# A change to a kernel

A Trainium2 kernel in raw Bass. Each change is traced through the code before it is run; then its result is given, and at the end why.

## The inputs

From the reference program:

~~~python
kernel_name = 'mk_xattn_ffn_d1_seqx_r8_9e6e47'
~~~

The reference program's inputs, by name, type and shape:

~~~text
x: float32 [16, 128, 256]
fside_S2_0: float32 [128]
ctx_2048: float32 [16, 128, 256]
L0_xattn_k: float32 [16, 256]
L0_ffn_Wg: float32 [16, 256]
L0_ffn_W1: float32 [16, 176, 256]
L0_ffn_W3: float32 [16, 176, 256]
L0_ffn_W2: float32 [16, 256, 176]
L0_ffn_Ws1: float32 [352, 256]
L0_ffn_Ws3: float32 [352, 256]
L0_ffn_Ws2: float32 [256, 352]
~~~

## The kernel

This version passes the check below. Parts that the changes do not touch are left out, as marked.

~~~python
from contextlib import ExitStack
import numpy as np
import concourse.bass as bass
from concourse import mybir
ALU = mybir.AluOpType
ACT = mybir.ActivationFunctionType
AX_X = mybir.AxisListType.X
F32 = mybir.dt.float32
BF16 = mybir.dt.bfloat16
I32 = mybir.dt.int32
U32 = mybir.dt.uint32
P = 128
B, D, L = 16, 128, 256
H, C = 16, 8
HH = H // 2
UNITS = B * D // P
LB = L // P
KV = HH * P
EPS = 1e-5
E, TOPK, G = 16, 4, 4
GE = E // G
TOP_G = 2
INTER = 176
HI = INTER // 2
NSH = 2
TOK = B * D
REGION = TOK + P
TILES = TOK * TOPK // P + E
ROW = L + 2 * E
SW = NSH * INTER
CHUNKS = tuple((c, min(P, SW - c)) for c in range(0, SW, P))
GT = 4
GROUPS = UNITS // GT
TB = GT
BATCHES = UNITS // TB
ROUTE0 = 6
# ... lines 37 to 45 stand in the diff
    with ExitStack() as ctx:
        def sb(name, shape, dt=F32):
            return ctx.enter_context(nc.sbuf_tensor(name, shape, dt))
        def sem(name):
            return ctx.enter_context(nc.semaphore(name))
        heads_ps = [ctx.enter_context(nc.psum_tensor(f"heads{i}", [P, 1024], F32)) for i in range(2)]
        bank = [heads_ps[i // 2][:, i % 2 * 512:(i % 2 + 1) * 512] for i in range(4)]
        bank += [ctx.enter_context(nc.psum_tensor(f"bank{i}", [P, 512], F32)) for i in range(4, 8)]
        w13 = sb("w13", [P, E, LB, 2 * INTER])
        ws13 = sb("ws13", [P, LB, 2, SW])
# ... lines 56 to 59 left out
        ctx_rep = sb("ctx_rep", [P, 2, HH, L])
        kv = sb("kv", [P, 2, LB, KV])
        prod = sb("prod", [P, 2, HH // 2, L])
        ctx_n = sb("ctx_n", [P, 2, L])
        ctx_tr = sb("ctx_tr", [P, 2, LB, P])
        v = sb("v", [P, 2, L])
        vc = sb("vc", [P, 2, L])
        skip = sb("skip", [P, 2, L])
        spread = sb("spread", [P, L])
        resid = sb("resid", [P, UNITS, L])
        rows = sb("rows", [P, UNITS, ROW])
        xn_tr_all = sb("xn_tr_all", [P, UNITS, LB, P])
# ... lines 72 to 76 left out
        ident = sb("ident", [P, P])
# ... lines 78 to 81 left out
        before = sb("before", [P, P], BF16)
# ... lines 83 to 88 left out
        io_t = sb("io_t", [1, TILES])
        pad_row = sb("pad_row", [P, 2, ROW])
        top8 = sb("top8", [P, UNITS, 8])
        top_i = sb("top_i", [P, UNITS, 8], U32)
# ... lines 93 to 99 stand in the diff
        wide_rep = ctx_rep[:].rearrange("p q h l -> p (q h l)")
        NE = TB * E
        SMALL = 192
        ROUTING = 18 * NE + SMALL
        tmp = [late[:, 0:ROUTING], late[:, ROUTING:2 * ROUTING], late[:, 0:ROUTING], wide_rep[:, 0:ROUTING]]
        wide_m = kv_flat[0:1, 2048:2048 + TILES * E].rearrange("p (t e) -> p t e", e=E)
        meta = kv_flat[0:1, 2048 + TILES * E:2048 + TILES * (E + 6)].rearrange("p (i t) -> p i t", i=6)
# ... lines 107 to 111 left out
        xg = [carve(ROW) for _ in range(DEPTH)]
        x_tr = [carve(L).rearrange("p (b n) -> p b n", b=LB) for _ in range(2)]
        act1 = [carve(INTER) for _ in range(2)]
        hid = [carve(INTER) for _ in range(2)]
        hid_tr = [carve(2 * P)[0:HI, :].rearrange("p (b n) -> p b n", b=2) for _ in range(2)]
        y_sb = [carve(L) for _ in range(DEPTH)]
        picked = carve(2 * DEPTH).rearrange("p (b i) -> p b i", i=2)
        act_s = [kv_flat[:, 3 * GT * P:4 * GT * P], prod[:, 0, 0:2, :].rearrange("p h l -> p (h l)")]
# ... lines 120 to 134 stand in the diff
        tr_ps = bank[6][:, 0:L].rearrange("p (b n) -> p b n", b=LB)
        xn_ps = bank[7][:, 0:L].rearrange("p (b n) -> p b n", b=LB)
        logit_ps = bank[7][:, 256:256 + E]
        rank_ps = [bank[i][:, at:at + NE].rearrange("p (t e) -> p t e", e=E) for i, at in
                   ((5, 256), (5, 256), (6, 0), (6, NE))]
        count_ps = bank[6][:, 256:256 + UNITS * E].rearrange("p (t e) -> p t e", e=E)
        up_ps = [bank[i][:, 0:2 * INTER] for i in (0, 1)]
        ht_ps = [bank[i][0:HI, 0:2 * P].rearrange("p (b n) -> p b n", b=2) for i in (2, 3)]
        dn_ps = [bank[i][:, 0:L] for i in (4, 5)]
        xt_ps = [bank[i][:, 0:L].rearrange("p (b n) -> p b n", b=LB) for i in (6, 7)]
        wait_taken = sem("wait_taken")
        toep_in = [sem(f"toep_in{n}") for n in range(4)]
        bias_in, wg_in, wsh_in, w_in = sem("bias_in"), sem("wg_in"), sem("wsh_in"), sem("w_in")
        x_in = [sem(f"x_in{n}") for n in range(5)]
        ctr_in, cn_in, cr_in = ([sem(f"{n}{q}") for q in range(2)] for n in ("ctx_tr_in", "ctx_n_in", "ctx_rep_in"))
        const = sem("const")
        skipw_ready, sums_ready = sem("skipw_ready"), sem("sums_ready")
        m1, q1, e1, p1, b1 = sem("mean1"), sem("square1"), sem("vareps1"), sem("rstd1"), sem("shift1")
        v_ready, vc_ready, vt_ps = sem("v_ready"), sem("vc_ready"), sem("vt_ps")
        kv_ready = sem("kv_ready")
        conv_done, prod_ready, even_done, sum_done = sem("conv_done"), sem("prod_ready"), sem("even_done"), sem("sum_done")
        g_done, skip_ready, xa_ready, resid_ready = sem("g_done"), sem("skip_ready"), sem("xa_ready"), sem("resid_ready")
        m2, q2, e2, p2, b2 = sem("mean2"), sem("square2"), sem("vareps2"), sem("rstd2"), sem("shift2")
        row_ready, xt_done, xnt_all = sem("row_ready"), sem("xt_done"), sem("xnt_all")
        logits_done, logits_ready = sem("logits_done"), sem("logits_ready")
        r = sem("route_step")
        counted, pad_ready = sem("counted"), sem("pad_ready")
        mx_sub, exp_done, sel_ready, rank_done, slots_ready, map_ready = (
            sem("mx_sub"), sem("exp_done"), sem("sel_ready"), sem("rank_done"), sem("slots_ready"), sem("map_ready"))
        scattered, padded = sem("scattered"), sem("padded")
        s_up, s_silu, s_hid, s_down = sem("shared_up"), sem("shared_silu"), sem("shared_hid"), sem("shared_down")
        rows_in = [sem(f"rows_in{b}") for b in range(DEPTH)]
        xtr_ps, xtr_ready, up_done, silu_done, hid_ready, ht_done, htr_ready, dn_done = (
# ... lines 168 to 178 stand in the diff
            part = v[:, q, :]
            return bass.AP(part.tensor, part.offset + P - 1, [list(part.ap[0]), [P, LB], [-1, P]])
        def at_least(eng, s, n):
            if isinstance(n, int) and n <= 0:
                return
            eng.wait_ge(s, n)
        def part(eng):
            eng.sem_inc(wait_taken, 1)
# ... lines 187 to 199 stand in the diff
            def load_x(lo, hi, landed):
                sp.dma_start(resid[:, lo:hi, :], x_d[lo:hi].rearrange("u p l -> p u l")).then_inc(landed, 16)
            def load_tr(u):
                if u >= 2:
                    sp.wait_ge(kv_ready, u - 1)
                sp.dma_start(ctx_tr[:, u % 2, :, :].rearrange("p b n -> p (b n)"), ctxt_d[u]).then_inc(ctr_in[u % 2], 16)
            def load_n(u):
# ... lines 207 to 209 left out
                sp.dma_start(ctx_n[:, u % 2, :], ctx_d[u]).then_inc(cn_in[u % 2], 16)
            def load_rep(u):
                if u >= 2:
                    sp.wait_ge(prod_ready, (u - 1) * 2)
                src = ctxr_d[u].unsqueeze(1).to_broadcast([2 * C, C, HH * L])
                sp.dma_start(ctx_rep[:, u % 2, :, :].rearrange("p h l -> p (h l)"), src).then_inc(cr_in[u % 2], 16)
            def load_expert(e, landed):
                sp.dma_start(w13[:, bass.ds(e, 1), :, :].rearrange("p a b n -> p (a b n)"),
                             w13_d[:, bass.ds(e, 1), :, :].rearrange("p a b n -> p (a b n)")).then_inc(landed, 16)
                sp.dma_start(w2[:, bass.ds(e, 1), :, :].rearrange("p a b n -> p (a b n)"),
                             w2_d[:, bass.ds(e, 1), :, :].rearrange("p a b n -> p (a b n)")).then_inc(landed, 16)
# ... lines 221 to 236 left out
            for u in range(2, UNITS):
# ... lines 238 to 242 left out
                elif u == 12:
                    sp.dma_start(ws13[:], ws13_d).then_inc(wsh_in, 16)
# ... lines 245 to 250 left out
            with sp.Fori(E - LATE, E) as e:
                load_expert(e, w_in)
            sp.wait_ge(pad_ready, 1)
            with sp.Fori(0, E) as e:
                at = sp.value_load(pad_at[0:1, bass.ds(e, 1)], min_val=0, max_val=E * REGION)
                sp.dma_start(rows_d[bass.ds(at, P)], pad_row[:, 0, :]).then_inc(padded, 16)
            sp.dma_start(rows_d[E * REGION:E * REGION + P], pad_row[:, 1, :]).then_inc(padded, 16)
            sp.wait_ge(map_ready, 1)
# ... lines 259 to 294 stand in the diff
                nc.scalar.activation(spread[:], x, ACT.Identity, scale=-1.0 / L, accum_out=ln[:, u, 0:1]).then_inc(m, 1)
                act.wait_ge(m, u + 1)
                nc.scalar.activation(spread[:], x, ACT.Square, bias=ln[:, u, 0:1], accum_out=ln[:, u, 1:2]
                                     ).then_inc(sq, 1)
                act.wait_ge(sq, u + 1)
                nc.scalar.activation(ln[:, u, 2:3], ln[:, u, 1:2], ACT.Identity, scale=1.0 / L, bias=eps[:]
# ... lines 301 to 307 left out
            def shift1(u):
                act.wait_ge(p1, u + 1)
                nc.scalar.activation(ln1[:, u, 4:5], ln1[:, u, 0:1], ACT.Identity, scale=ln1[:, u, 3:4]).then_inc(b1, 1)
            def shift2(u):
                act.wait_ge(p2, u + 1)
                nc.scalar.activation(ln2[:, u, 4:5], ln2[:, u, 0:1], ACT.Identity, scale=ln2[:, u, 3:4]).then_inc(b2, 1)
            def norm1(u):
# ... lines 315 to 318 left out
                nc.scalar.activation(v_forward(u % 2), resid[:, u, :].rearrange("p (b n) -> p b n", b=LB), ACT.Identity,
                                     bias=ln1[:, u, 4:5], scale=ln1[:, u, 3:4]).then_inc(v_ready, 1)
            def norm2(u):
                act.wait_ge(b2, u + 1)
                nc.scalar.activation(rows[:, u, 0:L], resid[:, u, :], ACT.Identity,
                                     bias=ln2[:, u, 4:5], scale=ln2[:, u, 3:4]).then_inc(row_ready, 1)
            def copy_xn(u):
                act.wait_ge(xt_done, u + 1)
                nc.scalar.activation(xn_tr_all[:, u, :, :], xn_ps, ACT.Copy).then_inc(xnt_all, 1)
            def copy_logits(u):
                act.wait_ge(logits_done, u + 1)
                nc.scalar.activation(logits[:, u, :], logit_ps, ACT.Copy).then_inc(logits_ready, 1)
# ... lines 331 to 356 left out
            def src_tr(w, p):
                if not (isinstance(w, int) and w < 2):
                    act.wait_ge(up_done, w - 1)
                act.wait_ge(xtr_ps, w + 1)
                nc.scalar.activation(x_tr[p], xt_ps[p], ACT.Copy).then_inc(xtr_ready, 1)
            def silu(w, p):
                act.wait_ge(up_done, w + 1)
                if not (isinstance(w, int) and w < 2):
                    act.wait_ge(hid_ready, w - 1)
                nc.scalar.activation(act1[p], up_ps[p][:, 0:INTER], ACT.Silu).then_inc(silu_done, 1)
            def store_y(t, p, b, before):
                act.wait_ge(dn_done, t + 1)
                at_least(act, y_sent[b], before * 16)
                nc.scalar.activation(y_sb[b], dn_ps[p], ACT.Copy).then_inc(y_ready, 1)
            def silu_shared(s):
                rows_c = CHUNKS[s % len(CHUNKS)][1]
# ... lines 373 to 375 left out
                nc.scalar.activation(act_s[s % 2][0:rows_c, :], bank[2 * (s % 2)][0:rows_c, :], ACT.Silu
# ... lines 377 to 392 left out
            nc.scalar.preload_act_table(ACT.Silu)
            for s in range(3, GROUPS * len(CHUNKS)):
                silu_shared(s)
            src_tr(0, 0)
# ... lines 397 to 412 stand in the diff
            def done(ins):
                n[0] += 1
                ins.then_inc(const, 1)
                pool.wait_ge(const, n[0])
            done(nc.gpsimd.memset(neg_half[:], -0.5))
            done(nc.gpsimd.memset(eps[:], EPS))
            done(nc.gpsimd.memset(ident[:], 0.0))
            done(nc.gpsimd.affine_select(out=ident[:], in_=ident[:], compare_op=ALU.not_equal, fill=1.0, base=0,
# ... lines 421 to 447 left out
            def scatter(u, choices):
                pool.wait_ge(slots_ready, u // TB + 1)
                pool.wait_ge(row_ready, u + 1)
                for k in choices:
                    pool.indirect_dma_start(
                        rows_d, bass.IndirectOffsetOnAxis(ap=slot_i[:, u, k:k + 1].bitcast(U32), axis=0),
                        rows[:, u, :], None).then_inc(scattered, 16)
# ... lines 455 to 489 left out
            x_work(UNITS - 1)
            rstd2(UNITS - 1)
            for u in range(UNITS - ROUTE0 - TB, UNITS):
# ... lines 493 to 506 stand in the diff
                dve.wait_ge(ctr_in[u % 2], 16 * (u // 2 + 1))
                dve.wait_ge(vt_ps, u + 1)
                if u >= 2:
                    dve.wait_ge(conv_done, 2 * (u - 1))
                nc.vector.tensor_tensor(
                    kv[:, u % 2, :, :].rearrange("p b (g i j) -> p (b g) i j", i=C, j=C),
                    tr_ps.rearrange("p b (g i) -> p (b g) i", i=C).unsqueeze(3).to_broadcast([P, LB * 2 * HH, C, C]),
                    ctx_tr[:, u % 2, :, :].rearrange("p b (g j) -> p (b g) j", j=C).unsqueeze(2)
                    .to_broadcast([P, LB * 2 * HH, C, C]), ALU.mult).then_inc(kv_ready, 1)
            def product(u, par):
# ... lines 517 to 521 left out
                nc.vector.tensor_tensor(prod[:, par, :, :], y_ps[par], ctx_rep[:, u % 2, par::2, :],
                                        ALU.mult).then_inc(prod_ready, 1)
            def add_x(u):
                dve.wait_ge(sum_done, u + 1)
                nc.vector.tensor_tensor(resid[:, u, :], o_ps, resid[:, u, :], ALU.add).then_inc(xa_ready, 1)
            def skip_term(u):
# ... lines 528 to 530 left out
                nc.vector.tensor_tensor(skip[:, u % 2, :], g_ps, ctx_n[:, u % 2, :], ALU.mult).then_inc(skip_ready, 1)
# ... lines 532 to 538 left out
            def then(ins):
                n[0] += 1
                ins.then_inc(r, 1)
                dve.wait_ge(r, n[0])
            def flat(b, i):
                return tmp[b][:, i * NE:(i + 1) * NE]
            def te(b, i):
                return flat(b, i).rearrange("p (t e) -> p t e", e=E)
            def tgg(b, i):
                return flat(b, i).rearrange("p (t g o) -> p t g o", g=G, o=G)
            def small(b, at, width):
                return tmp[b][:, 10 * NE + at:10 * NE + at + width]
            def onehot(b):
                return tmp[b][:, 10 * NE + SMALL:14 * NE + SMALL].rearrange("p (t k e) -> p t k e", t=TB, k=TOPK)
            def wide(b):
                return tmp[b][:, 14 * NE + SMALL:18 * NE + SMALL]
            def tiles_of(b):
                return slice(b * TB, (b + 1) * TB)
            def less_max(b):
                lg = logits[:, tiles_of(b), :]
                mx = small(b, 0, TB)
                dve.wait_ge(logits_ready, (b + 1) * TB)
# ... lines 561 to 582 left out
            def keep_groups(b):
                rank, top = small(b, 64, TB * G), small(b, 96, TB * G)
# ... lines 585 to 590 left out
            def choose(b):
                for t in range(TB):
                    last = nc.vector.max(top8[:, b * TB + t, :], te(b, 5)[:, t, :])
                then(last)
                for t in range(TB):
                    last = nc.vector.max_index(top_i[:, b * TB + t, :], top8[:, b * TB + t, :], te(b, 5)[:, t, :])
                then(last)
            def choices(b):
                idx_f = small(b, 128, TB * TOPK).rearrange("p (t k) -> p t k", k=TOPK)
                then(nc.vector.tensor_copy(idx_f, top_i[:, tiles_of(b), 0:TOPK]))
                then(nc.vector.tensor_tensor(onehot(b), idx_f.unsqueeze(3).to_broadcast([P, TB, TOPK, E]),
                                             io_e[:].unsqueeze(1).unsqueeze(1).to_broadcast([P, TB, TOPK, E]),
                                             ALU.is_equal))
            def marks(b):
                then(nc.vector.tensor_tensor(te(b, 4), onehot(b)[:, :, 0, :], onehot(b)[:, :, 1, :], ALU.add))
                then(nc.vector.tensor_tensor(te(b, 6), onehot(b)[:, :, 2, :], onehot(b)[:, :, 3, :], ALU.add))
                then(nc.vector.tensor_tensor(te(b, 7), te(b, 4), te(b, 6), ALU.add))
                nc.vector.tensor_copy(sel_bf[:, tiles_of(b), :], te(b, 7)).then_inc(sel_ready, 1)
# ... lines 609 to 617 stand in the diff
            def slot_of_expert(b):
                dve.wait_ge(rank_done, b + 1)
                then(nc.vector.tensor_tensor(te(b, 2), rank_ps[b],
                                             io_reg[:].unsqueeze(1).to_broadcast([P, TB, E]), ALU.add))
            def slots(b):
                wv = wide(b).rearrange("p (t k e) -> p t k e", k=TOPK, e=E)
                then(nc.vector.tensor_tensor(wv, onehot(b), te(b, 2).unsqueeze(2).to_broadcast([P, TB, TOPK, E]),
                                             ALU.mult))
# ... lines 626 to 630 left out
            upto = [meta[:, 1, 0:E], meta[:, 1, E:2 * E]]
            def rows_per_expert():
                dve.wait_ge(counted, 1)
                then(nc.vector.tensor_reduce(cnt, count_ps[0:1].rearrange("p t e -> p e t"), AX_X, ALU.add))
                nc.vector.tensor_tensor(pad_at[:], cnt, io_reg[0:1, :], ALU.add).then_inc(pad_ready, 1)
# ... lines 636 to 651 left out
            def tiles_before():
                then(nc.vector.tensor_tensor(wide_m, wide_m, tiles_e.unsqueeze(1).to_broadcast([1, TILES, E]),
                                             ALU.mult))
            def count_before():
                then(nc.vector.tensor_reduce(meta[:, 3, :], wide_m, AX_X, ALU.add))
            def first_rows():
                then(nc.vector.tensor_tensor(meta[:, 4, :], io_t[:], meta[:, 3, :], ALU.subtract))
                then(nc.vector.tensor_scalar(meta[:, 5, :], meta[:, 2, :], float(REGION), None, ALU.mult))
# ... lines 660 to 671 stand in the diff
                                                    ALU.add, ALU.mult))
                nc.vector.tensor_tensor(tile_e[:], meta[:, 3, :], meta[:, 2, :], ALU.add).then_inc(map_ready, 1)
            for u in range(UNITS):
                b, stage = (u - ROUTE0) // TB, (u - ROUTE0) % TB
# ... lines 676 to 705 left out
            def hidden(t, p, b):
                dve.wait_ge(silu_done, t + 1)
                if not (isinstance(t, int) and t < 2):
                    dve.wait_ge(ht_done, t - 1)
                dve.wait_ge(taken, t + 1)
                nc.vector.scalar_tensor_tensor(hid[p], act1[p], picked[:, b, 0:1], up_ps[p][:, INTER:],
                                               ALU.mult, ALU.mult).then_inc(hid_ready, 1)
            def copy_h(w, p):
                dve.wait_ge(ht_done, w + 1)
                if not (isinstance(w, int) and w < 2):
                    dve.wait_ge(dn_done, w - 1)
                nc.vector.tensor_copy(hid_tr[p], ht_ps[p]).then_inc(htr_ready, 1)
            def hidden_shared(s):
# ... lines 719 to 722 left out
                    dve.wait_ge(s_down, GT * (g - 1))
                nc.vector.tensor_tensor(hid_s[g % 2][0:rows_c, c, :], act_s[s % 2][0:rows_c, :],
                                        bank[2 * (s % 2) + 1][0:rows_c, :], ALU.mult).then_inc(s_hid, 1)
            def add_z(u):
# ... lines 727 to 738 stand in the diff
                nc.vector.tensor_copy(picked[:, b, :].unsqueeze(2),
                                      src[:, L:].rearrange("p (i e) -> p i e", e=E)[:, :, bass.ds(e, 1)]
                                      ).then_inc(taken, 1)
            def place(t, b, before):
                at_least(dve, y_sent[b], before * 16)
                nc.vector.tensor_copy(dest_i[b][:, 0:1], picked[:, b, 1:2]).then_inc(dest_ready, 1)
# ... lines 745 to 787 left out
            add_z(9)
            tiles_before()
            count_before()
            hidden_shared(10)
# ... lines 792 to 798 stand in the diff
            add_z(13)
            add_z(14)
            add_z(15)
            def routed_step(t, b, before):
                take(t, b, before)
                if not (isinstance(t, int) and t == 0):
# ... lines 805 to 822 stand in the diff
                pe.wait_ge(v_ready, u + 1)
                if u >= 1:
                    pe.wait_ge(kv_ready, u)
                for blk in range(LB):
                    last = nc.tensor.transpose(tr_ps[:, blk, :], v[:, u % 2, blk * P:(blk + 1) * P], ident[:])
                last.then_inc(vt_ps, 1)
            def convolve(u, par):
# ... lines 830 to 837 left out
                for i in range(HH // 2):
# ... lines 839 to 841 left out
                    last = nc.tensor.matmul(y_ps[par][:, i, P:], kv[:, q, 1, h * P:(h + 1) * P],
                                            toep[:, q * HH + h, 0:P], start=False, stop=True)
                last.then_inc(conv_done, 1)
            def sums(u, par):
# ... lines 846 to 850 left out
                for c in range(4):
                    last = nc.tensor.matmul(bank[4][32 * c:32 * c + 32, 0:L], sum_i[:, par, :],
                                            prod[:, par, c, :], start=par == 0, stop=par == 1)
                last.then_inc(sum_done if par else even_done, 1)
# ... lines 855 to 861 left out
            def transpose_xn(u):
# ... lines 863 to 866 left out
                for blk in range(LB):
                    last = nc.tensor.transpose(xn_ps[:, blk, :], rows[:, u, blk * P:(blk + 1) * P], ident[:])
                last.then_inc(xt_done, 1)
            def router(u):
# ... lines 871 to 873 left out
                for blk in range(LB):
                    last = nc.tensor.matmul(logit_ps, xn_tr_all[:, u, blk, :], wg[:, blk, :],
                                            start=blk == 0, stop=blk == LB - 1)
                last.then_inc(logits_done, 1)
            def ranks(b):
                lo, hi = b * TB, (b + 1) * TB
                pe.wait_ge(sel_ready, b + 1)
                if b < 2:
                    pe.wait_ge(skip_ready, ROUTE0 + TB * b + 3)
# ... lines 883 to 885 left out
                for t in range(hi - 1):
                    to = max(t + 1, lo)
                    last = nc.tensor.matmul(rank_ps[b][:, to - lo:, :], ones[:],
                                            sel_bf[:, t:t + 1, :].to_broadcast([P, hi - to, E]),
                                            start=False, stop=t == hi - 2)
                last.then_inc(rank_done, 1)
# ... lines 892 to 908 left out
                if u >= 2:
                    router(u - 2)
            expert_of = [pe.alloc_register(f"expert_of{b}") for b in range(DEPTH)]
            def up(t, p, b):
                pe.reg_load(expert_of[b], tile_e[0:1, bass.ds(t, 1)])
                e = pe.snap(expert_of[b], min_val=0, max_val=E - 1)
                if not (isinstance(t, int) and t < 2):
                    pe.wait_ge(hid_ready, t - 1)
                pe.wait_ge(xtr_ready, t + 1)
                for blk in range(LB):
                    last = nc.tensor.matmul(up_ps[p], x_tr[p][:, blk, :],
                                            w13[:, bass.ds(e, 1), blk, :].rearrange("p a n -> p (a n)"),
                                            start=blk == 0, stop=blk == LB - 1)
                last.then_inc(up_done, 1)
            def turn_h(w, p):
                pe.wait_ge(hid_ready, w + 1)
                if not (isinstance(w, int) and w < 2):
                    pe.wait_ge(htr_ready, w - 1)
                for c in range(2):
# ... lines 928 to 936 stand in the diff
                if not (isinstance(t, int) and t < 2):
                    pe.wait_ge(xtr_ready, t - 1)
                for blk in range(LB):
                    last = nc.tensor.transpose(xt_ps[p][:, blk, :], src[:, blk * P:(blk + 1) * P], ident[:])
                last.then_inc(xtr_ps, 1)
            def up_shared(s):
# ... lines 943 to 947 left out
                for w in range(2):
                    for blk in range(LB):
                        last = nc.tensor.matmul(
# ... lines 951 to 953 left out
                last.then_inc(s_up, 1)
            def down_shared(u):
# ... lines 956 to 959 left out
                for c, (_, rows_c) in enumerate(CHUNKS):
                    last = nc.tensor.matmul(dn_ps[u % 2], hid_s[g % 2][0:rows_c, c, i * P:(i + 1) * P],
                                            ws2[0:rows_c, c, :], start=c == 0, stop=c == len(CHUNKS) - 1)
                last.then_inc(s_down, 1)
            def down(t, p, b):
                e = pe.snap(expert_of[b], min_val=0, max_val=E - 1)
                if not (isinstance(t, int) and t < 2):
                    pe.wait_ge(y_ready, t - 1)
                pe.wait_ge(htr_ready, t + 1)
                for c in range(2):
                    last = nc.tensor.matmul(dn_ps[p], hid_tr[p][:, c, :],
                                            w2[:, bass.ds(e, 1), c, :].rearrange("p a n -> p (a n)"),
                                            start=c == 0, stop=c == 1)
                last.then_inc(dn_done, 1)
            sums(UNITS - 1, 0)
# ... lines 975 to 1003 left out
            for _ in range(KEEP_WARM):
                nc.tensor.transpose(xt_ps[1][:, 0, :], ident[:], ident[:])
            turn_x(0, 0, 0, 0)
            pe.wait_ge(z_added, UNITS)
            def routed_step(t, b, before):
                p = b % 2
# ... lines 1010 to 1033 stand in the diff
    from concourse.bass_utils import run_bass_kernel_spmd
    def tiles(a):
        a = np.asarray(a).reshape(B // 2, 2, 2, HH, C, L).transpose(0, 2, 3, 1, 4, 5)
        return a.reshape(UNITS, P, L)
    ctx_u = tiles(ctx_2048)
    ctx_g = np.asarray(ctx_2048).reshape(B // 2, 2, 2, HH, C, L).transpose(0, 2, 1, 4, 3, 5)
    up_w = np.concatenate([np.asarray(L0_ffn_W1), np.asarray(L0_ffn_W3)], axis=1)
# ... lines 1041 to 1063 left out
~~~

## The check

Each version is built for the chip and then run in the instruction-level simulator with its race detector on. The run must end, and the outputs must be finite and agree with the reference within bounds. A version can fail by a data race, a semaphore race, a deadlock, NaN or inf, wrong values, a read of memory that it has not written, or a refusal by the build. The simulator fills memory that was never written with NaN and refuses most reads of bytes that still belong to an earlier tile.

## Change 1, to the kernel above

~~~diff
--- before.py
+++ after.py
@@ -37,9 +37,11 @@
 KEEP_WARM = 16
 WARM_UP = 40
 LATE = 4
-PAIRS = (0, 3, 6, 9, 12)
-SINGLES = (2, 5, 8, 11, 14, 15)
 DEPTH = 4
+LIVE = TILES - 1
+RINGED = 64
+LAST = LIVE - RINGED
+PARTS = UNITS // 2
 def build(nc, x_d, ctx_d, ctxt_d, ctxr_d, toep_d, bias_d, wg_d, w13_d, w2_d, ws13_d, ws2_d, out_d):
     rows_d = nc.dram_tensor("rows_scratch", ((E + 1) * REGION, ROW), F32, kind="Internal").ap()
     y_d = nc.dram_tensor("y_scratch", (TOPK * TOK + 2 * E * P, L), F32, kind="Internal").ap()
@@ -93,7 +95,7 @@
         sel_bf = sb("sel_bf", [P, UNITS, E], BF16)
         slot_i = sb("slot_i", [P, UNITS, TOPK], I32)
         tile_e = sb("tile_e", [1, TILES], I32)
-        tile_row = sb("tile_row", [1, TILES + DEPTH], I32)
+        tile_row = sb("tile_row", [1, TILES + TOPK * DEPTH], I32)
         pad_at = sb("pad_at", [1, E], I32)
         kv_flat = kv[:].rearrange("p q b n -> p (q b n)")
         late = w13[:, E - LATE:E, :, :].rearrange("p e b n -> p (e b n)")
@@ -120,15 +122,16 @@
         hid_s = [mem.rearrange("p (c n) -> p c n", c=len(CHUNKS))
                  for mem in (wide_rep[:, 2560:2560 + 3 * GT * P], kv_flat[:, 0:3 * GT * P])]
         dest_i = [sb(f"dest_i{i}", [P, 1], I32) for i in range(DEPTH)]
-        def fin_in_memory(mem, at, n):
-            return mem[:, at:at + n * TOPK * L].rearrange("p (u k l) -> p u k l", u=n, k=TOPK)
-        rep_mem, tr_mem = ctx_rep[:].rearrange("p q h l -> p (q h l)"), xn_tr_all[:].rearrange("p u b n -> p (u b n)")
-        prod_mem, rows_mem = prod[:].rearrange("p g h l -> p (g h l)"), rows[:].rearrange("p u r -> p (u r)")
-        fin2 = [fin_in_memory(mem, at * 2 * TOPK * L, 2)
-                for mem, at in ((rep_mem, 0), (rep_mem, 1), (tr_mem, 0), (tr_mem, 1), (kv_flat, 0))]
-        fin1 = [fin_in_memory(mem, at, 1)[:, 0]
-                for mem, at in ((kv_flat, 2 * TOPK * L), (kv_flat, 3 * TOPK * L), (prod_mem, 0), (prod_mem, TOPK * L),
-                                (rows_mem, DEPTH * ROW), (rows_mem, DEPTH * ROW + TOPK * L))]
+        picked_last = sb("picked_last", [P, LAST, 2])
+        dest_last = sb("dest_last", [P, LAST], I32)
+        up_sb = [skip[:, i, 0:INTER] for i in range(2)]
+        def parts(*mems):
+            return [mem[:, at:at + 2 * L].rearrange("p (u l) -> p u l", u=2)
+                    for mem, n in mems for at in range(0, n * 2 * L, 2 * L)]
+        slot_parts = [parts((wide_rep, PARTS)), parts((xn_tr_all[:].rearrange("p u b n -> p (u b n)"), PARTS)),
+                      parts((kv_flat, PARTS)),
+                      parts((prod[:].rearrange("p g h l -> p (g h l)"), 4), (ws13[:].rearrange("p b w n -> p (b w n)"), 2),
+                            (ctx_n[:].rearrange("p q l -> p (q l)"), 1), (ctx_tr[:].rearrange("p q b n -> p (q b n)"), 1))]
         y_ps = [mem[:, :].rearrange("p (h l) -> p h l", l=L) for mem in heads_ps]
         o_ps = bank[4][:, 0:L]
         g_ps = bank[5][:, 0:L]
@@ -168,11 +171,11 @@
             sem("xtr_ps"), sem("xtr_ready"), sem("up_done"), sem("silu_done"), sem("hid_ready"), sem("ht_done"),
             sem("htr_ready"), sem("dn_done"))
         taken, dest_ready, z_added, y_ready = sem("taken"), sem("dest_ready"), sem("z_added"), sem("y_ready")
-        tail_in = [sem(f"tail_in{b}") for b in range(DEPTH)]
+        last_in, last_taken, last_dest, up_copied = sem("last_in"), sem("last_taken"), sem("last_dest"), sem("up_copied")
         y_sent = [sem(f"y_sent{b}") for b in range(DEPTH)]
-        pair_in, single_in = ([sem(f"{n}_in{i}") for i in range(len(which))]
-                              for n, which in (("pair", PAIRS), ("single", SINGLES)))
-        fa, fb, fo, sum_ps, sum_out = sem("fin_a"), sem("fin_b"), sem("fin_o"), sem("sum_ps"), sem("sum_out")
+        slot_in = [sem(f"slot_in{s}") for s in range(TOPK - 1)]
+        part_in = [sem(f"part_in{i}") for i in range(PARTS)]
+        added, finished = sem("added"), sem("finished")
         out_sent = sem("out_sent")
         block = ctx.enter_context(nc.Block())
         def v_forward(q):
@@ -187,13 +190,11 @@
         def routed(eng, step):
             for t in range(2 * DEPTH):
                 step(t, t % DEPTH, t // DEPTH)
-            with eng.Fori(2, TILES // DEPTH - 1) as it:
+            with eng.Fori(2, RINGED // DEPTH) as it:
                 for b in range(DEPTH):
                     step(it * DEPTH + b, b, it)
-            for b in range(DEPTH):
-                step(TILES - DEPTH + b, b, TILES // DEPTH - 1)
-        def tail_tile(t):
-            return isinstance(t, int) and t > TILES - DEPTH
+        def is_last(t):
+            return isinstance(t, int) and t >= RINGED
         C_IDENT, C_SUM, C_BLOCKS, C_ALL = 4, 5, 8, 19
         @block.sync
         def _(sp):
@@ -259,36 +260,39 @@
             sp.wait_ge(padded, 16 * (E + 1))
             sp.wait_ge(scattered, 16 * UNITS * TOPK)
             def gather(t, b, before):
-                if tail_tile(t):
-                    at = sp.value_load(tile_row[0:1, t:t + 1], min_val=0, max_val=E * REGION)
-                    sp.dma_start(rows[:, b, :], rows_d[bass.ds(at, P)]).then_inc(tail_in[b], 16)
-                    return
                 if not (isinstance(t, int) and t < DEPTH):
                     sp.wait_ge(xtr_ps, t - (DEPTH - 1))
                     sp.wait_ge(taken, t - (DEPTH - 1))
                 at = sp.value_load(tile_row[0:1, bass.ds(t, 1)], min_val=0, max_val=E * REGION)
                 sp.dma_start(xg[b], rows_d[bass.ds(at, P)]).then_inc(rows_in[b], 16)
-            routed(sp, gather)
-            sends = [sp.value_load(tile_row[0:1, TILES + b:TILES + b + 1], min_val=16 * (TOPK * UNITS // DEPTH),
-                                   max_val=16 * (TILES // DEPTH)) for b in range(DEPTH)]
+            def gather_last(j):
+                at = sp.value_load(tile_row[0:1, bass.ds(j + RINGED, 1)], min_val=0, max_val=E * REGION)
+                sp.dma_start(rows[:, bass.ds(j, 1), :].rearrange("p a r -> p (a r)"), rows_d[bass.ds(at, P)]
+                             ).then_inc(last_in, 16)
+            for t in range(2 * DEPTH):
+                gather(t, t % DEPTH, t // DEPTH)
+            gather_last(LAST - 1)
+            with sp.Fori(2, RINGED // DEPTH) as it:
+                for b in range(DEPTH):
+                    gather(it * DEPTH + b, b, it)
+                gather_last(it - 2)
+            y_v = y_d[0:TOPK * TOK].rearrange("(k u p) l -> k p u l", k=TOPK, p=P)
+            for k in range(TOPK):
+                sends = [sp.value_load(tile_row[0:1, TILES + k * DEPTH + b:TILES + k * DEPTH + b + 1],
+                                       min_val=16 * (UNITS // DEPTH) * (k + 1), max_val=16 * (TILES // DEPTH))
+                         for b in range(DEPTH)]
+                for b in range(DEPTH):
+                    sp.wait_ge(y_sent[b], sends[b])
+                for i in range(PARTS):
+                    landed = part_in[i] if k == TOPK - 1 else slot_in[k]
+                    sp.dma_start(slot_parts[k][i], y_v[k, :, 2 * i:2 * i + 2, :]).then_inc(landed, 16)
+            for i in range(PARTS):
+                sp.wait_ge(finished, i + 1)
+                sp.dma_start(out_d[2 * i:2 * i + 2].rearrange("u p l -> p u l"), resid[:, 2 * i:2 * i + 2, :]
+                             ).then_inc(out_sent, 16)
+            sp.wait_ge(out_sent, 16 * PARTS)
             for b in range(DEPTH):
-                sp.wait_ge(y_sent[b], sends[b])
-            y_v = y_d[0:TOPK * TOK].rearrange("(k n) l -> n k l", k=TOPK)
-            for i, u in enumerate(SINGLES):
-                if i < len(PAIRS):
-                    for w in range(2):
-                        sp.dma_start(fin2[i][:, w], y_v[(PAIRS[i] + w) * P:(PAIRS[i] + w + 1) * P]).then_inc(pair_in[i], 16)
-                sp.dma_start(fin1[i], y_v[u * P:(u + 1) * P]).then_inc(single_in[i], 16)
-            for i, u in enumerate(SINGLES):
-                if i < len(PAIRS):
-                    sp.wait_ge(fo, i + 1)
-                    sp.dma_start(out_d[PAIRS[i]:PAIRS[i] + 2].rearrange("u p l -> p u l"),
-                                 resid[:, PAIRS[i]:PAIRS[i] + 2, :]).then_inc(out_sent, 16)
-                sp.wait_ge(sum_out, i + 1)
-                sp.dma_start(out_d[u], resid[:, u, :]).then_inc(out_sent, 16)
-            sp.wait_ge(out_sent, 16 * (len(PAIRS) + len(SINGLES)))
-            for b in range(DEPTH):
-                sp.wait_ge(y_sent[b], 16 * (TILES // DEPTH))
+                sp.wait_ge(y_sent[b], 16 * ((LIVE - 1 - b) // DEPTH + 1))
         @block.scalar
         def _(act):
             def moments(x, ln, u, m, sq, e):
@@ -397,16 +401,30 @@
             def routed_step(t, b, before):
                 p = b % 2
                 silu(t, p)
-                if not (isinstance(t, int) and t == TILES - 1):
-                    src_tr(t + 1, 1 - p)
+                src_tr(t + 1, 1 - p)
                 if not (isinstance(t, int) and t < 2):
                     store_y(t - 2, p, (b - 2) % DEPTH, before if b >= 2 else before - 1)
+            def copy_up(t, p):
+                act.wait_ge(last_taken, t - RINGED + 1)
+                nc.scalar.activation(up_sb[p], up_ps[p][:, INTER:], ACT.Identity, scale=picked_last[:, t - RINGED, 0:1]
+                                     ).then_inc(up_copied, 1)
+            def copy_h(w, p):
+                act.wait_ge(ht_done, w + 1)
+                act.wait_ge(dn_done, w - 1)
+                nc.scalar.activation(hid_tr[p], ht_ps[p], ACT.Copy).then_inc(htr_ready, 1)
             routed(act, routed_step)
-            store_y(TILES - 2, 0, DEPTH - 2, TILES // DEPTH - 1)
-            store_y(TILES - 1, 1, DEPTH - 1, TILES // DEPTH - 1)
-            for i, u in enumerate(SINGLES):
-                act.wait_ge(sum_ps, i + 1)
-                nc.scalar.activation(resid[:, u, :], bank[6 + i % 2][:, 0:L], ACT.Copy).then_inc(sum_out, 1)
+            for t in range(RINGED, LIVE):
+                p = t % 2
+                silu(t, p)
+                if t + 1 < LIVE:
+                    src_tr(t + 1, 1 - p)
+                copy_up(t, p)
+                if t > RINGED:
+                    copy_h(t - 1, 1 - p)
+                store_y(t - 2, p, (t - 2) % DEPTH, (t - 2) // DEPTH)
+            copy_h(LIVE - 1, (LIVE - 1) % 2)
+            for t in range(LIVE - 2, LIVE):
+                store_y(t, t % 2, t % DEPTH, t // DEPTH)
         @block.gpsimd
         def _(pool):
             n = [0]
@@ -493,14 +511,31 @@
                 scatter(u, range(TOPK))
             def send(t, b):
                 pool.wait_ge(y_ready, t + 1)
-                pool.wait_ge(dest_ready, t + 1)
+                if is_last(t):
+                    pool.wait_ge(last_dest, 1)
+                    dest = dest_last[:, t - RINGED:t - RINGED + 1]
+                else:
+                    pool.wait_ge(dest_ready, t + 1)
+                    dest = dest_i[b][:, 0:1]
                 part(pool)
                 pool.indirect_dma_start(
-                    y_d, bass.IndirectOffsetOnAxis(ap=dest_i[b][:, 0:1].bitcast(U32), axis=0),
+                    y_d, bass.IndirectOffsetOnAxis(ap=dest.bitcast(U32), axis=0),
                     y_sb[b], None).then_inc(y_sent[b], 16)
-            with pool.Fori(0, TILES // DEPTH) as it:
+            def multiply(t, p):
+                pool.wait_ge(silu_done, t + 1)
+                pool.wait_ge(up_copied, t - RINGED + 1)
+                pool.wait_ge(ht_done, t - 1)
+                nc.gpsimd.tensor_tensor(hid[p], act1[p], up_sb[p], ALU.mult).then_inc(hid_ready, 1)
+            with pool.Fori(0, RINGED // DEPTH - 1) as it:
                 for b in range(DEPTH):
                     send(it * DEPTH + b, b)
+            for t in range(RINGED - DEPTH, RINGED - 2):
+                send(t, t % DEPTH)
+            for t in range(RINGED, LIVE):
+                multiply(t, t % 2)
+                send(t - 2, (t - 2) % DEPTH)
+            for t in range(LIVE - 2, LIVE):
+                send(t, t % DEPTH)
         @block.vector
         def _(dve):
             def kv_blocks(u):
@@ -609,9 +644,15 @@
             def places(b):
                 out = rows[:, tiles_of(b), :]
                 then(nc.vector.tensor_tensor(out[:, :, L:L + E], te(b, 7), te(b, 3), ALU.mult))
-                then(nc.vector.scalar_tensor_tensor(te(b, 8), onehot(b)[:, :, 2, :], 2.0, onehot(b)[:, :, 1, :],
-                                                    ALU.mult, ALU.add))
-                then(nc.vector.scalar_tensor_tensor(te(b, 9), onehot(b)[:, :, 3, :], 3.0, te(b, 8), ALU.mult, ALU.add))
+                idx_f, rank = (small(b, at, TB * TOPK).rearrange("p (t k) -> p t k", k=TOPK) for at in (128, 144))
+                below = te(b, 8).rearrange("p t (k j) -> p t k j", k=TOPK)
+                then(nc.vector.tensor_tensor(below, idx_f.unsqueeze(3).to_broadcast([P, TB, TOPK, TOPK]),
+                                             idx_f.unsqueeze(2).to_broadcast([P, TB, TOPK, TOPK]), ALU.is_gt))
+                then(nc.vector.tensor_reduce(rank, below, AX_X, ALU.add))
+                wv = wide(b).rearrange("p (t k e) -> p t k e", k=TOPK, e=E)
+                then(nc.vector.tensor_tensor(wv, onehot(b), rank.unsqueeze(3).to_broadcast([P, TB, TOPK, E]), ALU.mult))
+                then(nc.vector.tensor_reduce(te(b, 9), wide(b).rearrange("p (t k e) -> p t e k", k=TOPK, e=E), AX_X,
+                                             ALU.add))
                 then(nc.vector.scalar_tensor_tensor(out[:, :, L + E:], te(b, 9), float(TOK),
                                                     io_tok[:, tiles_of(b)].unsqueeze(2).to_broadcast([P, TB, E]),
                                                     ALU.mult, ALU.add))
@@ -660,12 +701,15 @@
                 then(nc.vector.scalar_tensor_tensor(meta[:, 3, :], meta[:, 4, :], float(P), meta[:, 5, :],
                                                     ALU.mult, ALU.add))
                 then(nc.vector.tensor_scalar(tile_row[:, 0:TILES], meta[:, 3, :], float(E * REGION), None, ALU.min))
-            def last_send():
-                holds = meta[:, 5, :]
-                then(nc.vector.tensor_tensor(holds, io_t[:], upto[0][:, E - 1:E].to_broadcast([1, TILES]), ALU.is_lt))
-                then(nc.vector.tensor_reduce(meta[:, 4, 0:DEPTH], holds.rearrange("p (j b) -> p b j", b=DEPTH),
-                                             AX_X, ALU.add))
-                then(nc.vector.tensor_scalar(tile_row[:, TILES:], meta[:, 4, 0:DEPTH], 16.0, None, ALU.mult))
+            def last_sends():
+                holds = wide_m.rearrange("p t e -> p (t e)")[:, 0:TOPK * TILES]
+                then(nc.vector.tensor_tensor(holds.rearrange("p (k t) -> p k t", k=TOPK),
+                                             io_t[:].unsqueeze(1).to_broadcast([1, TOPK, TILES]),
+                                             upto[0][:, E - TOPK:].unsqueeze(2).to_broadcast([1, TOPK, TILES]), ALU.is_lt))
+                counts = wide_m.rearrange("p t e -> p (t e)")[:, TOPK * TILES:TOPK * (TILES + DEPTH)]
+                then(nc.vector.tensor_reduce(counts.rearrange("p (k b) -> p k b", k=TOPK),
+                                             holds.rearrange("p (k j b) -> p k b j", k=TOPK, b=DEPTH), AX_X, ALU.add))
+                then(nc.vector.tensor_scalar(tile_row[:, TILES:], counts, 16.0, None, ALU.mult))
             def tile_experts():
                 then(nc.vector.tensor_scalar(meta[:, 5, :], meta[:, 2, :], E - 0.5, None, ALU.is_gt))
                 then(nc.vector.scalar_tensor_tensor(meta[:, 3, :], meta[:, 4, :], float(-E), meta[:, 5, :],
@@ -727,12 +771,8 @@
                 dve.wait_ge(s_down, u + 1)
                 nc.vector.tensor_tensor(resid[:, u, :], dn_ps[u % 2], resid[:, u, :], ALU.add).then_inc(z_added, 1)
             def take(t, b, before):
-                if tail_tile(t):
-                    src = rows[:, b, :]
-                    dve.wait_ge(tail_in[b], 16)
-                else:
-                    src = xg[b]
-                    dve.wait_ge(rows_in[b], before * 16 + 16)
+                src = xg[b]
+                dve.wait_ge(rows_in[b], before * 16 + 16)
                 if not (isinstance(t, int) and t < DEPTH):
                     dve.wait_ge(dest_ready, t + (1 - DEPTH))
                 e = dve.value_load(tile_e[0:1, bass.ds(t, 1)], min_val=0, max_val=E - 1)
@@ -792,7 +832,7 @@
             add_z(10)
             add_z(11)
             first_rows()
-            last_send()
+            last_sends()
             tile_experts()
             hidden_shared(11)
             add_z(12)
@@ -805,18 +845,31 @@
                     copy_h(t - 1, 1 - b % 2)
                 hidden(t, b % 2, b)
                 place(t, b, before)
+            def take_last(j):
+                e = dve.value_load(tile_e[0:1, RINGED + j:RINGED + j + 1], min_val=0, max_val=E - 1)
+                nc.vector.tensor_copy(picked_last[:, j, :].unsqueeze(2),
+                                      rows[:, j, L:].rearrange("p (i e) -> p i e", e=E)[:, :, bass.ds(e, 1)]
+                                      ).then_inc(last_taken, 1)
             routed(dve, routed_step)
-            copy_h(TILES - 1, 1)
-            for i, u in enumerate(PAIRS):
-                dve.wait_ge(pair_in[i], 32)
-                nc.vector.tensor_tensor(fin2[i][:, :, 0:2, :], fin2[i][:, :, 0:2, :], fin2[i][:, :, 2:4, :], ALU.add
-                                        ).then_inc(fa, 1)
-                dve.wait_ge(fa, i + 1)
-                nc.vector.tensor_tensor(fin2[i][:, :, 0, :], fin2[i][:, :, 0, :], fin2[i][:, :, 1, :], ALU.add
-                                        ).then_inc(fb, 1)
-                dve.wait_ge(fb, i + 1)
-                nc.vector.tensor_tensor(resid[:, u:u + 2, :], fin2[i][:, :, 0, :], resid[:, u:u + 2, :], ALU.add
-                                        ).then_inc(fo, 1)
+            dve.wait_ge(last_in, 16 * LAST)
+            for j in range(3):
+                take_last(j)
+            copy_h(RINGED - 1, 1)
+            for j in range(3, LAST):
+                take_last(j)
+            dve.wait_ge(last_taken, LAST)
+            nc.vector.tensor_copy(dest_last[:], picked_last[:, :, 1]).then_inc(last_dest, 1)
+            for k in range(TOPK):
+                if k < TOPK - 1:
+                    dve.wait_ge(slot_in[k], 16 * PARTS)
+                for i in range(PARTS):
+                    if k == TOPK - 1:
+                        dve.wait_ge(part_in[i], 16)
+                    if k > 0:
+                        dve.wait_ge(added, PARTS * (k - 1) + i + 1)
+                    to = resid[:, 2 * i:2 * i + 2, :]
+                    nc.vector.tensor_tensor(to, to, slot_parts[k][i], ALU.add
+                                            ).then_inc(finished if k == TOPK - 1 else added, 1)
         @block.tensor
         def _(pe):
             def transpose_v(u):
@@ -928,9 +981,9 @@
                     last = nc.tensor.transpose(ht_ps[p][:, c, :], hid[p][:, c * HI:(c + 1) * HI], ident[:])
                 last.then_inc(ht_done, 1)
             def turn_x(t, p, b, before):
-                if tail_tile(t):
-                    src = rows[:, b, :]
-                    pe.wait_ge(tail_in[b], 16)
+                if is_last(t):
+                    src = rows[:, t - RINGED, :]
+                    pe.wait_ge(last_in, 16 * LAST)
                 else:
                     src = xg[b]
                     pe.wait_ge(rows_in[b], before * 16 + 16)
@@ -1010,24 +1063,16 @@
                 up(t, p, b)
                 if not (isinstance(t, int) and t == 0):
                     turn_h(t - 1, 1 - p)
-                if not (isinstance(t, int) and t == TILES - 1):
+                if not (isinstance(t, int) and t == LIVE - 1):
                     turn_x(t + 1, 1 - p, (b + 1) % DEPTH, before + 1 if b == DEPTH - 1 else before)
                 if not (isinstance(t, int) and t < 2):
                     down(t - 2, p, (b - 2) % DEPTH)
             routed(pe, routed_step)
-            turn_h(TILES - 1, 1)
-            down(TILES - 2, 0, DEPTH - 2)
-            down(TILES - 1, 1, DEPTH - 1)
-            pe.wait_ge(xtr_ready, TILES)
-            for i, u in enumerate(SINGLES):
-                pe.wait_ge(single_in[i], 16)
-                if i >= 2:
-                    pe.wait_ge(sum_out, i - 1)
-                nc.tensor.matmul(bank[6 + i % 2][:, 0:L], ident[:], resid[:, u, :], start=True, stop=False)
-                for k in range(TOPK):
-                    last = nc.tensor.matmul(bank[6 + i % 2][:, 0:L], ident[:], fin1[i][:, k, :],
-                                            start=False, stop=k == TOPK - 1)
-                last.then_inc(sum_ps, 1)
+            for t in range(RINGED, LIVE):
+                routed_step(t, t % DEPTH, t // DEPTH)
+            turn_h(LIVE - 1, (LIVE - 1) % 2)
+            for t in range(LIVE - 2, LIVE):
+                down(t, t % 2, t % DEPTH)
 def kernel(x, fside_S2_0, ctx_2048, L0_xattn_k, L0_ffn_Wg, L0_ffn_W1, L0_ffn_W3, L0_ffn_W2, L0_ffn_Ws1, L0_ffn_Ws3,
            L0_ffn_Ws2):
     import concourse.bacc as bacc
~~~

### Trace

1. The hunks in order, without judgement.
 - Constants: TILES = 2048*4/128 + 16 = 80, so LIVE = 79, RINGED = 64, LAST = 15, PARTS = 8.
 - `tile_row` grows to 80 + 16 entries.
 - New `picked_last`, `dest_last`, `up_sb` (on `skip`) and `slot_parts` (on `wide_rep`, `xn_tr_all`, `kv_flat`, `prod`, `ws13`, `ctx_n`, `ctx_tr`).
 - Semaphores: `tail_in` and the final-sum ones go; `last_in`, `last_taken`, `last_dest`, `up_copied`, `slot_in`, `part_in`, `added`, `finished` arrive.
 - `routed` covers tiles 0..63.
 - SP: gathers 64 ring tiles, puts 15 more in `rows`, then loads four slots and stores the output.
 - ACT: for tiles 64..78 it also does `copy_up` and `copy_h`.
 - Pool: `multiply` for 64..78 and the sends.
 - DVE: ranks by expert index, `last_sends`, `take_last`, final adds.
 - PE: tiles 64..78 read `rows`; the final matmuls go.

2. Is 79 tiles enough? The sum of ceil(c/128) with counts summing to 8192 is at most (8192 + 16*127)/128 = 79.875, so 79. Pool sends 0..59 in the loop, then 60 and 61, then t-2 = 62..76, then 77 and 78: 79 sends. The closing waits are 16*20 for b = 0, 1, 2 and 16*19 for b = 3, which matches.

3. Ranks: `below[k,j] = idx_k > idx_j` is viewed as [P,4,4,4], which fits te(b,8)'s 16 columns per tile. The reduction over j gives the number of smaller chosen experts. `wide(b)` = onehot * rank, reduced over k, gives te(b,9). Each step goes through `then`, so read-after-write is ordered. `rank` takes small columns 144..159, inside 192. Other uses of those columns and the call order are in left-out lines.

4. `last_sends`: a rank-k choice has expert index at most 12+k, and `upto[0][:, E-TOPK:]` holds running totals for experts 12..15; the old code used entry 15 as the total. `holds` takes columns 0..319 of `wide_m` and `counts` 320..335, out of 1280. `count_before()` has already consumed `wide_m`. The minimum for k=0 is 16 tiles, 4 per ring, 64 = `16 * (UNITS // DEPTH)`. This closes.

5. Does the early read of slot k meet a later send's write? Slot k's rows belong to tiles below the counted total. Each `store_y` waits `y_sent[b]` at `before * 16`, so only one send per b is in flight and the count is exact, as the Trainium skill's DMA page wants (one semaphore per in-flight slot). Later sends write other rows.

6. `slot_parts` sizes: `wide_rep`, `xn_tr_all` and `kv_flat` have 4096 columns = 8*512. For k=3: `prod` 2048 = 4 parts, `ws13` 1408 >= 1024, `ctx_n` 512, `ctx_tr` 512. Former readers precede `pe.wait_ge(z_added, UNITS)` or DVE's routed work, and SP reaches the loads through `y_sent`, `y_ready`, `dn_done`. The memory behind `carve` is left out.

7. `rows` as a gather target: j = 14 is issued after gather(7), j = 0..13 in the loop trips 2..15. SP has waited for `scattered` in full, and gather(7) has waited `xtr_ps >= 4`, which follows PE's reads of `rows`. `last_in` is shared, but both consumers wait 16*15 = 240, the total. Gather(63) needs only `xtr_ps >= 60` and `taken >= 60`, while turn_x(64) comes in PE step 63, so there is no cycle.

8. `up_sb` and `hid`: copy_up(66) rewrites up_sb[0] after silu(66), which waits `hid_ready >= 65`, meaning multiply(64) is done. up(66) on PE waits the same before overwriting up_ps[0]. multiply(t) waits `ht_done >= t-1`, so turn_h(t-2) has read hid[p]. Pool's operands are all SBUF, as the PSUM page demands of GpSimd.

9. `hid_ready` now has two incrementers: DVE for tiles 0..63, Pool for 64 on. Can Pool's 65th increment come before DVE's 64th? multiply(64) waits `up_copied >= 1`, copy_up(64) waits `last_taken >= 1`, and take_last(0) sits behind hidden(63) on DVE, a strict FIFO queue per the Trainium skill. This is ordered.

10. `htr_ready` also has two: DVE `copy_h` for 0..63, ACT `copy_h` for 64..78. Is ACT's copy_h(64) ordered after DVE's copy_h(63)? DVE's order after step 63 is the `last_in` wait, take_last(0), (1), (2), then `copy_h(RINGED - 1, 1)`, then take_last(3) and on. ACT at t=65 runs silu(65), src_tr(66), copy_up(65), copy_h(64). copy_up(65) waits `last_taken >= 2`, satisfied by take_last(1), before DVE's copy_h(63). The first count implying copy_h(63) is 4, asked for only by copy_up(67).

11. Could PE supply the order instead? ACT's copy_h(64) waits `ht_done >= 65` and `dn_done >= 63`.
 - turn_h(64), in PE step 65, waits `hid_ready >= 65` and `htr_ready >= 63`; 63 means copies 0..62.
 - down(62), in step 64, waits `htr_ready >= 63`, again copies 0..62.
 - down(63) waits `htr_ready >= 64`, but stands after turn_h(64) in step 65, so it does not hold back `ht_done = 65`.
 - silu(65) needs up_done 66 and hid_ready 64; src_tr(66) needs xtr_ps 67, from turn_x(66), which needs xtr_ready 65. None touches copy 63.
 - store_y(62) needs dn_done 63; multiply(64) needs `ht_done >= 63`.
 No path leads from DVE's copy_h(63) to ACT's copy_h(64).

12. Consequence: with `htr_ready` at 63, DVE's copy_h(63) and ACT's copy_h(64) can both be ready. Either can raise it to 64. If ACT's comes first, down(63)'s wait `htr_ready >= 64` passes and the matmul reads hid_tr[1] before DVE writes it. The likely timing has DVE first, so values may come out right, but two unordered increments can meet one wait.

13. Remaining places. `added` and `finished` come from DVE alone and step one at a time. `slot_in[k]` is waited on at 128, the full count; `part_in[i]` at 16. `dest_last` is one copy after `last_taken >= 15`, and sends 64 on wait `last_dest`. ACT's copy_h(t-1) needs turn_h(t-1), which needs multiply(t-1), ahead of send(t-3) on Pool, so the tail does not deadlock.

14. Weighing: tile counts, ranks, slot memories and the `hid_ready` handover close. The `htr_ready` handover from DVE to ACT at tiles 63/64 does not: DVE's 64th and ACT's 65th increments are unordered, and down(63) waits on 64. The unordered pair exists on every schedule; the wrong read of hid_tr[1] occurs only on some. The forecast is a semaphore race, with a data race on hid_tr as the second candidate.

Verdict before the run: it fails with a semaphore race (chance of passing: 12 in 100).

### Result

The version deadlocked.

~~~text
DeadlockException: Deadlock detected!
simulate(): machine quiescent with 6 timeline(s) still parked — deadlock:
  The program has branches, so an instruction said to be still to come may never run.
  Core 0: PE is stuck at I-5016 (EventSemaphore, just before kernel.py:993): rows_in0 (Sem165) is 256 and must be >= 272. Everything found on this core that adds to it has run; SP I-405 (DMACopy, kernel.py:267) is the last in program order.
  Core 0: ACT is stuck at I-1297 (Activation, kernel.py:365): xtr_ps (Sem169) is 64 and must be >= 65. PE I-4857 (Matmult, kernel.py:993) adds 1 on each pass of its loop, and PE is stuck in that loop at I-5016; 17 more instructions would add to it.
  Core 0: PL is stuck at I-2017 (EventSemaphore, just before kernel.py:521): y_ready (Sem180) is 61 and must be >= 62. ACT I-1265 (Activation, kernel.py:374) adds 1 on each pass of its loop, and ACT is stuck in that loop at I-1297; 20 more instructions would add to it.
  Core 0: DVE is stuck at I-3246 (EventSemaphore, just before kernel.py:761): ht_done (Sem174) is 63 and must be >= 64. PE I-4849 (Matmult, kernel.py:981) adds 1 on each pass of its loop, and PE is stuck in that loop at I-5016; 19 more instructions would add to it.
  Core 0: SP is stuck at I-593 (EventSemaphore, just before kernel.py:288): y_sent1 (Sem186) is 240 and must be >= 256. PL I-2020 (DMACopy, kernel.py:521) would add 16, but comes 2 instructions after I-2017, where PL is stuck; 4 more instructions would add to it.
~~~

## Trying a fix

PE waits for rows_in0 at 272; it stands at 256 and every add has run. That is 16 ring gathers of 16. In the last pass of the loop in `routed`, `it` is 15 and b is 3, so `turn_x(t + 1, ...)` means tile 64. There t is a loop value, `is_last` needs an int, and the ring branch asks rows_in[0] for 16*16 + 16. The new bound `eng.Fori(2, RINGED // DEPTH)` without peeled steps set this off; ACT at xtr_ps 64 and the rest wait behind PE. The repair can give tile 63's step a plain number; peeling four tiles in the helper restores the former shape. Steps 10 and 11 found another slip, htr_ready's handover: here ACT's copy_h(64) can be made to wait for DVE's 64th increment.

~~~diff
--- before.py
+++ after.py
@@ -191,7 +191,9 @@
             for t in range(2 * DEPTH):
                 step(t, t % DEPTH, t // DEPTH)
-            with eng.Fori(2, RINGED // DEPTH) as it:
+            with eng.Fori(2, RINGED // DEPTH - 1) as it:
                 for b in range(DEPTH):
                     step(it * DEPTH + b, b, it)
+            for b in range(DEPTH):
+                step(RINGED - DEPTH + b, b, RINGED // DEPTH - 1)
         def is_last(t):
             return isinstance(t, int) and t >= RINGED
@@ -412,4 +414,5 @@
                 act.wait_ge(ht_done, w + 1)
                 act.wait_ge(dn_done, w - 1)
+                act.wait_ge(htr_ready, w)
                 nc.scalar.activation(hid_tr[p], ht_ps[p], ACT.Copy).then_inc(htr_ready, 1)
             routed(act, routed_step)
~~~

With t = 63 an int, `turn_x(64)` reads `rows` and waits for last_in at 240, which SP's 15 gathers supply. The new ACT wait for htr_ready at 64 needs DVE's copy_h(63), which needs turn_h(63) in PE step 64 and down(61); neither waits for ACT's copy_h(64), so no cycle arises. The four peeled steps on PE and DVE add register loads to the code. The larger risk is a slot or scratch overlap in left-out lines, which the deadlock hid. Chance of passing: 77 in 100.

The patched version passed the check.

The run confirms that the stall is gone and that the tail runs to its end with correct outputs; it was not run on a chip. Peeling cures the fault and keeps all 15 `rows` gathers. Only PE's step needed it; ACT's and DVE's peeled steps are extra code. The wait in `copy_h` orders ACT's first copy after DVE's last; no run tested it alone, so the `htr_ready` race is not proven to be one that the checker reports.

## Why change 1 failed

The choice made by `isinstance(t, int)` is settled when the kernel is built, once for the whole loop body, so a loop must not reach across the switch from ring to `rows`. The rule comes from the code and the message.

Before the change, the loop stopped four tiles short and the test was `t > TILES - DEPTH`. Its last trip turned tile 76, which SP also gathered into `xg[0]`; tiles 77 to 79 were turned in peeled steps, where t was an int.

A chip would hang too: the Trainium skill's page on debugging hangs lists unsatisfiable semaphore waits as a cause (not run).

The trace in hindsight. Step 7 went wrong. It placed `turn_x(64)` in PE step 63 and closed with "so there is no cycle", assuming that tile 64 would read `rows`. It did not evaluate `return isinstance(t, int) and t >= RINGED` for a loop value, nor compare the resulting wait with ring 0's gathers. Both were printed. Step 1's "tiles 64..78 read `rows`" carries the same error, and step 13's statement that the tail does not deadlock skipped the entry to it.

The race of steps 10 to 12 follows from the printed waits: ACT's increment is ordered neither after `down(63)`'s wait nor after the increments that it counts. It lies beyond the stall, so step 14 ranked it first wrongly. The patched version orders the two increments. Step 9's handover of `hid_ready` was left as it was, and the patched version passed with it.

To carry over. Where a helper chooses its buffer and semaphore by `isinstance(t, int)`, evaluate it for the look-ahead call on the loop's last trip, and compare the wait it yields with the producer's total on that semaphore.
